# A change to a kernel

A Trainium2 kernel in raw Bass. Each change is traced through the code before it is run; then its result is given, and at the end why.

## The inputs

From the reference program:

~~~python
kernel_name = 'mk_xattn_ffn_d4_seqx_r8_cc85b9'
~~~

The reference program's inputs, by name, type and shape:

~~~text
x: float32 [32, 64, 128]
ctx_1024: float32 [32, 64, 128]
mask_Bx1xSxS2_ik0: int32 [32, 1, 64, 64]
L0_ffn_w1: float32 [512, 128]
L0_ffn_conv_w: float32 [512, 1, 3]
L0_ffn_conv_b: float32 [512]
L0_ffn_w2: float32 [128, 512]
L1_xattn_Wk: float32 [128, 128]
L1_xattn_Wq: float32 [128, 128]
L1_xattn_Wv: float32 [128, 128]
L1_xattn_Wu: float32 [128, 128]
L1_xattn_bu: float32 [128]
L1_ffn_Wg: float32 [128, 8]
L1_ffn_bg: float32 [8]
L1_ffn_W1: float32 [8, 128, 512]
L1_ffn_b1: float32 [8, 512]
L1_ffn_W2: float32 [8, 512, 128]
L1_ffn_b2: float32 [8, 128]
L2_xattn_Wq: float32 [16, 128, 8]
L2_xattn_Wk: float32 [16, 128, 8]
L2_xattn_Wv: float32 [16, 128, 8]
L2_xattn_Wo: float32 [128, 128]
L2_xattn_bo: float32 [128]
L2_ffn_phi: float32 [128, 64, 32]
L2_ffn_W: float32 [64, 128, 128]
L2_ffn_b: float32 [64, 128]
L3_xattn_Wq: float32 [128, 128]
L3_xattn_bq: float32 [128]
L3_xattn_Wk: float32 [128, 128]
L3_xattn_bk: float32 [128]
L3_xattn_Wv: float32 [128, 128]
L3_xattn_bv: float32 [128]
L3_xattn_Wo: float32 [128, 128]
L3_xattn_bo: float32 [128]
L3_ffn_proj_w: float32 [6, 128]
L3_ffn_anchors: float32 [6, 6]
L3_ffn_routing_temp: float32 []
L3_ffn_w1: float32 [6, 128, 64]
L3_ffn_w2: float32 [6, 64, 128]
~~~

## The kernel

This version passes the check below. Parts that the changes do not touch are left out, as marked.

~~~python
from contextlib import ExitStack
import concourse.bass as bass
from concourse import mybir
F32 = mybir.dt.float32
BF16 = mybir.dt.bfloat16
I32 = mybir.dt.int32
ALU = mybir.AluOpType
ACT = mybir.ActivationFunctionType
AX = mybir.AxisListType
B, S, D = 32, 64, 128
N = B * S
T = N // 128
G = 4
TILES = 39
# ... lines 15 to 38 left out
class Norm:
    def __init__(self, nc, core, st, name, banks, by_quarters=False):
        self.nc, self.core, self.banks, self.by_quarters = nc, core, banks, by_quarters
# ... lines 42 to 49 left out
    def variances(self, dve, g):
        dve.wait_ge(self.stats_done, 4 * g + 4)
        for t in range(4 * g, 4 * g + 4):
            last = self.nc.vector.bn_aggr(self.meanvar[:, t, :], self.stats[:, t, :])
        last.then_inc(self.var_done, 1)
    def normalise(self, dve, g):
        nc, x, xn, cols = self.nc, self.core.x, self.core.xn, slice(4 * g, 4 * g + 4)
        dve.wait_ge(self.std_done, g + 1)
        nc.vector.reciprocal(self.rstd[:, cols], self.std[:, cols]).then_inc(self.rstd_done, 1)
        dve.wait_ge(self.rstd_done, g + 1)
        nc.vector.scalar_tensor_tensor(self.shift[:, cols], self.meanvar[:, cols, 0], -1.0, self.rstd[:, cols],
                                       ALU.mult, ALU.mult).then_inc(self.shift_done, 1)
        for t in (4 * g, 4 * g + 1):
            nc.vector.tensor_scalar(xn[:, t, :], x[:, t, :], self.meanvar[:, t, 0:1], self.rstd[:, t:t + 1],
                                    ALU.subtract, ALU.mult).then_inc(self.xn_v, 1)
    def rows(self, g):
# ... lines 66 to 86 left out
    def turn(self, pe, g):
        for k in range(4):
            pe.wait_ge(self.xn_v if k < 2 else self.xn_a, 2 * g + k % 2 + 1)
            last = self.nc.tensor.transpose(self.banks[g][:, 128 * k:128 * k + 128], self.core.xn[:, 4 * g + k, :], self.core.ident[:])
        last.then_inc(self.turned_done, 1)
    def ready(self, pe, g):
        pe.wait_ge(self.xnT_a if g < G // 2 else self.xnT_v, g % 2 + 1)
class Queries:
    def __init__(self, nc, core, st, w, norm, banks, kT, own_values, values, ring):
        self.nc, self.core, self.w, self.norm, self.banks = nc, core, w, norm, banks
        self.kT, self.own_values, self.values, self.ring = kT, own_values, values, ring
        self.qT = core.xn[:].rearrange("p t d -> p (t d)")
        self.q_made, self.q_taken, self.zeroed = (st.sem(f"{w['name']}_{s}") for s in ("q_made", "q_taken", "zeroed"))
    def ask(self, pe, g):
        self.norm.ready(pe, g)
        self.nc.tensor.matmul(self.banks[g], self.w["Wq"][:], self.core.xnT[:, 512 * g:512 * g + 512], start=True, stop=True).then_inc(self.q_made, 1)
    def take_a(self, act, g):
        act.wait_ge(self.q_made, g + 1)
        self.nc.scalar.activation(self.qT[:, 512 * g:512 * g + 512], self.banks[g], ACT.Identity, bias=self.w["bq"][:, 0:1])
    def take_v(self, dve, g):
        dve.wait_ge(self.q_made, g + 1)
        self.nc.vector.tensor_scalar_add(self.qT[:, 512 * g:512 * g + 512], self.banks[g], self.w["bq"][:, 0:1])
    def lay_apart(self, pool):
        nc, T_, DK = self.nc, T, 8
        apart = self.values.rearrange("p (t m b g d) -> p t m b g d", t=T_, m=8, b=2, g=2)
        nc.gpsimd.memset(self.values, 0.0).then_inc(self.zeroed, 1)
        pool.wait_ge(self.zeroed, 1)
        for g in range(2):
            rows = slice(64 * g, 64 * g + 64)
            own = self.own_values[rows].rearrange("p (t b m d) -> p b t m d", b=2, m=8, d=DK)
            for b in range(2):
                nc.gpsimd.tensor_copy(apart[rows, :, :, b, g, :], own[:, b]).then_inc(self.zeroed, 1)
        pool.wait_ge(self.zeroed, 5)
    def clear(self, engine):
        engine.memset(self.values, 0.0).then_inc(self.zeroed, 1)
    def lay(self, g, copy):
        apart = self.values.rearrange("p (t m b g d) -> p t m b g d", t=T, m=8, b=2, g=2)
        rows = slice(64 * g, 64 * g + 64)
        own = self.own_values[rows].rearrange("p (t b m d) -> p b t m d", b=2, m=8, d=8)
        for b in range(2):
            copy(apart[rows, :, :, b, g, :], own[:, b]).then_inc(self.zeroed, 1)
    def spread(self, t):
        return spread_heads(self.nc, self.core, self.kT, self.ring[t % 4], t)
# ... lines 130 to 138 left out
        norm = Norm(nc, core, st, name, [st.ps(f"turned{i}", [128, 512])[:] for i in range(G)])
# ... lines 140 to 183 left out
def warp(nc, core):
# ... lines 185 to 187 left out
    with Step(nc, "warp") as st:
# ... lines 189 to 208 left out
        flat = lambda tile: tile.rearrange("p r s -> p (r s)")
        raw = root
        ahead, behind = slice(64, 96), slice(96, 128)
        spare = flat(dist2[:])
        after = spare[ahead, 0:W]
# ... lines 214 to 234 left out
        core.bit_meanvar = core.gates[:].rearrange("p t e -> p (t e)")[:, 0:2 * T].rearrange("p (t n) -> p t n", n=2)
# ... lines 236 to 242 left out
        sums_done, total_done, mean_done, per_mean_done = (st.sem("sums_done"), st.sem("total_done"), st.sem("mean_done"),
# ... lines 244 to 273 left out
        def _(pool):
# ... lines 275 to 296 left out
            nc.gpsimd.tensor_tensor(whole, table[ahead, R, 1:W], less, ALU.add).then_inc(whole_done, 1)
            nc.gpsimd.tensor_tensor(leaving, core.falling[ahead], slid, ALU.subtract).then_inc(meet_step, 1)
# ... lines 299 to 313 left out
        def _(act):
# ... lines 315 to 326 left out
            nc.scalar.activation(cq.rearrange("p q b k -> p b q k"), ctxT[:].rearrange("p (b q k) -> p b q k", q=4, k=16),
                                 ACT.Copy).then_inc(cq_done, 1)
# ... lines 329 to 331 left out
            for own, q, n in ((quarter(1), 3, 4), (quarter(1), 3, 0), (quarter(3), 2, None)):
                first, last = (0, 4 * S) if n == 4 else (4 * S, R * S) if n == 0 else (0, R * S)
                act.wait_ge(cost_in[q], 16)
                nc.scalar.activation(flat(mine[own])[:, first:last], flat(raw[own])[:, R * S - last:R * S - first][:, ::-1],
                                     ACT.Copy).then_inc(reversed_done, 1)
            act.wait_ge(core.loaded["l1"], core.l1["loads"])
            for g in range(G):
                act.wait_ge(part_done, 2 * g + 1)
                nc.scalar.activation(core.l1_asked[:, g, :, 1], by_head(dist_ps[0]), ACT.Copy).then_inc(v_read, 1)
# ... lines 341 to 344 left out
                nc.scalar.activation(by_head_keys[:, g], by_head(dist_ps[1]), ACT.Copy).then_inc(k_read, 1)
# ... lines 346 to 354 left out
            for g in range(G):
                act.wait_ge(keys_turned, g + 1)
                for i in range(2):
                    rows = slice(64 * i, 64 * i + 64)
# ... lines 359 to 363 left out
            nc.scalar.activation(core.biases[:, 2, :], last_bias, ACT.Copy).then_inc(bias_taken, 1)
# ... lines 365 to 374 left out
        def _(pe):
# ... lines 376 to 396 left out
            nc.tensor.matmul(total, core.ones[:], sums[:], start=True, stop=True).then_inc(total_done, 1)
# ... lines 398 to 411 left out
            def make_early(n, w):
                pe.wait_ge(core.loaded[w["name"]], w["loads"])
                of_parity = w["Wv"][:].rearrange("p (m g d) -> p g m d", g=2, d=8)
                for c in range(8):
                    if n or c >= 2:
                        pe.wait_ge(early_taken, 8 * n + c - 1)
                    bank = moved[2 + c % 2][:].rearrange("p k d -> p (k d)")
# ... lines 419 to 466 left out
        def _(dve):
# ... lines 468 to 488 left out
            dve.wait_ge(total_done, 1)
# ... lines 490 to 558 left out
            nc.vector.tensor_scalar(entries[ahead, 1, R - 1:R], meeting, -1.0, 2.0 * (S - 1), ALU.mult, ALU.add).then_inc(entered, 1)
# ... lines 560 to 596 left out
def bit_ffn(nc, core):
    H, C = 512, 4
    x, xn = core.x, core.xn
    with Step(nc, "bit") as st:
# ... lines 601 to 629 left out
        peak_done, step_done, per_done = st.sem("peak_done"), st.sem("step_done"), st.sem("per_done")
        raised_done, whole_done, scale_done = st.sem("raised_done"), st.sem("whole_done"), st.sem("scale_done")
        wholeT_done, wholeT_taken = st.sem("wholeT_done"), st.sem("wholeT_taken")
        down_done, added = st.sem("down_done"), st.sem("added")
        norm = Norm(nc, core, st, "ln2", [bank[:] for bank in up] + [turned[:].rearrange("p b s -> p (b s)")], True)
# ... lines 635 to 653 left out
        def _(pe):
# ... lines 655 to 681 left out
            def lower_tile(t):
                pe.wait_ge(wholeT_taken, t + 1)
                if t >= 2:
                    pe.wait_ge(added, t - 1)
# ... lines 686 to 718 left out
        def _(act):
            def normalise(g):
                act.wait_ge(shift_done, 2 if g else 1)
                for t in (4 * g + 2, 4 * g + 3):
                    last = nc.scalar.activation(xn[:, t, :], x[:, t, :], ACT.Identity, scale=rstd[:, t:t + 1], bias=shift[:, t:t + 1])
                last.then_inc(xn_a, 1)
            def take_in(g):
                act.wait_ge(turned_done, g + 1)
                mine = slice(8 * g, 8 * g + 8)
                nc.scalar.activation(inT[:, 1, mine, :], turned[:], ACT.Copy).then_inc(inT_done, 1)
                nc.scalar.activation(inT[:, 0, mine, 1:S], turned[:, :, 0:S - 1], ACT.Copy).then_inc(inT_done, 1)
                nc.scalar.activation(inT[:, 2, mine, 0:S - 1], turned[:, :, 1:S], ACT.Copy).then_inc(inT_done, 1)
# ... lines 731 to 735 left out
            def take_out(t):
# ... lines 737 to 739 left out
                nc.scalar.activation(wholeT[t % 2][:], wholeT_ps[t % 2][:], ACT.Copy).then_inc(wholeT_taken, 1)
# ... lines 741 to 771 left out
        def _(dve):
            def normalise(g):
                for t in (4 * g, 4 * g + 1):
                    last = nc.vector.tensor_scalar(xn[:, t, :], x[:, t, :], meanvar[:, t, 0:1], rstd[:, t:t + 1],
                                                   ALU.subtract, ALU.mult)
                last.then_inc(xn_v, 1)
# ... lines 778 to 795 left out
            def measure(t):
                dve.wait_ge(h_done, t + 1)
                own = slice(t, t + 1)
                nc.vector.tensor_reduce(peak[:, own], h[t % 3][:], AX.X, ALU.max, apply_absolute_value=True).then_inc(peak_done, 1)
                dve.wait_ge(peak_done, t + 1)
# ... lines 801 to 812 left out
            def add(t):
                dve.wait_ge(scale_done, t + 1)
                dve.wait_ge(down_done, t + 1)
                nc.vector.scalar_tensor_tensor(x[:, t, :], down[t % 2][:], scale[:, t:t + 1], x[:, t, :], ALU.mult,
                                               ALU.add).then_inc(added, 1)
# ... lines 818 to 840 left out
            for t in range(T + 3):
# ... lines 842 to 847 left out
                if t == T:
                    dve.wait_ge(added, 8)
# ... lines 850 to 853 left out
                if t == T + 1:
                    dve.wait_ge(added, 12)
# ... lines 856 to 863 left out
            dve.wait_ge(added, T)
# ... lines 865 to 874 left out
def attend(nc, core, name, score, value, output, mix_scale, spread, keys, prepared, next_norm, sets=1, loads=(), read=None,
# ... lines 876 to 879 left out
    with Step(nc, name) as st:
# ... lines 881 to 889 left out
        mix = st.ps("mix", [128, 512])
# ... lines 891 to 893 left out
        total_done, inv_done, share_done = st.sem("total_done"), st.sem("inv_done"), st.sem("share_done")
# ... lines 895 to 897 left out
        out_done, added = st.sem("out_done"), st.sem("added")
        both = [bank[:].rearrange("p n s -> p (n s)") for bank in scores]
        norm = Norm(nc, core, st, next_norm, [both[g // 2][:, 512 * (g % 2):512 * (g % 2) + 512] for g in range(G)])
# ... lines 901 to 907 left out
        def _(pool):
            def spread_keys(t):
# ... lines 910 to 915 left out
                spread(keys[t % 4], t).then_inc(keys_done, 1)
# ... lines 917 to 932 left out
        def _(pe):
# ... lines 934 to 940 left out
            def turn(t, j, done, free):
                pe.wait_ge(share_done, t + 1)
                if t:
                    pe.wait_ge(free, t)
                for k in range(4):
                    m = 4 * j + k
                    last = nc.tensor.transpose(turned[j][:, k, :], prob[t % 4][:, 2 * m:2 * m + 2, :], core.ident[:])
                last.then_inc(done, 1)
# ... lines 949 to 958 left out
            def put_out(t):
                pe.wait_ge(mixedT_done, t + 1)
                if t:
                    pe.wait_ge(added, t)
# ... lines 963 to 983 left out
            for g in range(G):
                if g == 3:
                    if not read:
                        pe.wait_ge(added, T)
                        keep_busy(nc, core, spare, 12)
                    norm.turn(pe, 3)
                if read:
                    norm.ready(pe, g)
                    read(pe, g, mix).then_inc(read_done, 1)
        @block.scalar
        def _(act):
# ... lines 995 to 1010 left out
            def take_turned(t, j, ready, done):
# ... lines 1012 to 1014 left out
                nc.scalar.activation(probT[t % 2][:, 4 * j:4 * j + 4, :], turned[j][:], ACT.Copy).then_inc(done, 1)
# ... lines 1016 to 1043 left out
        def _(dve):
# ... lines 1045 to 1053 left out
            def sum_up(t):
                dve.wait_ge(prob_done, t + 1)
                nc.vector.tensor_reduce(total[t % 2][:], prob[t % 4][:], AX.X, ALU.add).then_inc(total_done, 1)
            def invert(t):
                dve.wait_ge(total_done, t + 1)
# ... lines 1059 to 1061 left out
            def add(t):
                dve.wait_ge(out_done, t + 1)
                nc.vector.tensor_tensor(core.x[:, t, :], out[:, 0:128], core.x[:, t, :], ALU.add).then_inc(added, 1)
            for i in R:
# ... lines 1066 to 1079 left out
                if i == T + 1:
                    dve.wait_ge(added, 12)
# ... lines 1082 to 1089 left out
                if i == T + 3:
                    norm.normalise(dve, 1)
                    norm.normalise(dve, 2)
                    dve.wait_ge(added, 15)
                    for t in range(12, 15):
                        norm.statistics(t)
            dve.wait_ge(added, T)
# ... lines 1097 to 1149 left out
def choose_two(nc, st, dve, act_half, done, logits, first, weights, E):
# ... lines 1151 to 1159 left out
    for i, src in enumerate((logits, rest)):
# ... lines 1161 to 1164 left out
        nc.vector.tensor_tensor(equal[:], equal[:], first, ALU.mult).then_inc(step, 1)
# ... lines 1166 to 1191 left out
    core.moe_w1, core.moe_w2 = room("w1", [128, E, F]), room("w2", [128, E, C * D])
    core.sums = room("sums", [128, 2, 128], BF16)
    core.count, core.block_no, core.lane, core.spare_row = room("count", [128, 128]), room("block_no", [128, 2 * T]), room("lane", [128, 1]), room("spare_row", [128, TILES])
    core.moe_in = life.enter_context(nc.semaphore("moe_in"))
# ... lines 1196 to 1198 left out
def moe(nc, core):
    E, F, C, M = 8, 512, 4, 2 * T
    a, x, xn, xnT = core.a, core.x, core.xn, core.xnT
# ... lines 1202 to 1204 left out
    with Step(nc, "expert") as st:
# ... lines 1206 to 1216 left out
        rows = tables[:, 128 * M:128 * M + 2 * TILES * M].rearrange("p (m v j) -> p m v j", m=M, v=2)
# ... lines 1218 to 1245 left out
        flat = lambda bank: bank[:].rearrange("p c s -> p (c s)")
        norm = Norm(nc, core, st, "ln4", [up[0][:], up[1][:], flat(turned[0]), flat(turned[1])])
        values, ring = core.l1_keys[:].rearrange("p g j h k q -> p (g j h k q)"), core.l1_values[:].rearrange("p b q i k -> p (b q i k)")
        core.l2_values, core.l2_ring = values, [ring[:, 1024 * n:1024 * n + 1024] for n in range(4)]
        core.l2_queries = queries = Queries(nc, core, st, core.l2, norm, [bank[:] for bank in moved + down], core.early[:, 0:N],
                                            core.early[:, N:2 * N], values, core.l2_ring)
# ... lines 1252 to 1263 left out
        def _(sp):
            for g in range(G):
                sp.dma_start(rows_dram.rearrange("(t p) d -> p t d", p=128)[:, 4 * g:4 * g + 4, :], xn[:, 4 * g:4 * g + 4, :]).then_inc(stored, 16)
# ... lines 1267 to 1271 left out
        def _(pool):
# ... lines 1273 to 1288 left out
            queries.spread(0).then_inc(first_keys, 1)
# ... lines 1290 to 1292 left out
            pool.wait_ge(queries.zeroed, 1)
            queries.lay(1, nc.gpsimd.tensor_copy)
            pool.wait_ge(queries.zeroed, 5)
        @block.tensor
        def _(pe):
            def turn_taken(i):
# ... lines 1299 to 1340 left out
            experts = []
# ... lines 1342 to 1387 left out
        def _(act):
# ... lines 1389 to 1400 left out
            def take_hidden(i):
# ... lines 1402 to 1404 left out
                nc.scalar.activation(hiddenT[i % 2], turned[i % 2][:], ACT.Copy).then_inc(hiddenT_done, 1)
            def prepare_side(n):
# ... lines 1407 to 1409 left out
                nc.scalar.activation(side(k, t), core.ident[:], ACT.Copy, scale=share[:, 3 - k, t:t + 1]).then_inc(side_done, 1)
# ... lines 1411 to 1418 left out
            act.wait_ge(queries.zeroed, 1)
# ... lines 1420 to 1434 left out
        def _(dve):
# ... lines 1436 to 1441 left out
            first = core.first8[:].unsqueeze(1).broadcast_to([128, T, E])
# ... lines 1443 to 1494 left out
            experts = {}
# ... lines 1496 to 1512 left out
            def give(i):
# ... lines 1514 to 1516 left out
                nc.vector.tensor_tensor(given[i % RING], down[i % 2][:, 0:D],
                                        b2[:, bass.ds(experts[i], 1), :].rearrange("p e d -> p (e d)"), ALU.add).then_inc(given_done, 1)
# ... lines 1519 to 1552 left out
def head_attention(nc, core, name, w, masked, queries, next_norm, **read):
    qT, values = queries.qT, queries.values.rearrange("p (t m w) -> p t m w", t=T, m=8)
    def score(out, keys, t):
        keys = keys.rearrange("p (a b s) -> p a b s", a=8, b=2)
        for r in range(2):
            rows = slice(64 * r, 64 * r + 64)
# ... lines 1559 to 1577 left out
def l3_attention(nc, core):
    E = 6
# ... lines 1580 to 1588 left out
    head_attention(nc, core, "l3", core.l3, False, core.l3_queries, "ln7", read=code_group, on_act=take_codes)
def soft_moe(nc, core):
    a = core.a
    I, SC, P4 = 8, 256, 4
    with Step(nc, "soft") as st:
# ... lines 1594 to 1596 left out
        spread = [core.l3_ring[:].rearrange("p (t s) -> p t s", t=T), st.sb("spread1", [128, T, SC])]
# ... lines 1598 to 1606 left out
        slots = [st.sb(f"slots{n}", [128, 2, 2, SC]) for n in range(3)]
        outs = [st.sb(f"outs{n}", [128, 2, 2, 2, D]) for n in range(3)]
        acc = st.sb("acc", [128, T, D])
        own = st.sb("own", [128, I, T])
        neg = st.sb("neg", [128, I, T])
        gap = st.sb("gap", [128, I, T])
        scale = st.sb("scale", [128, I, T])
        sums = st.sb("sums", [128, I, T])
        token = st.sb("token", [128, 3, T])
        slot_ps = [st.ps(f"slot_ps{h}", [128, 2, SC]) for h in range(2)]
        turn_ps = [st.ps(f"turn_ps{n}", [128, 2, 2, 128]) for n in range(2)]
        expert_ps = [st.ps(f"expert_ps{c}", [128, 2, 2, D]) for c in range(2)]
        mix_ps = st.ps("mix_ps", [128, 4, D])
        swap_ps = st.ps("swap_ps", [128, 2, SC])
        W_in = [st.sem(f"W_in{p}") for p in range(2)]
        logit_done, logit_taken = st.sem("logit_done"), st.sem("logit_taken")
        high_step, tall_done, tall_swapped, peak_done = (st.sem("high_step"), st.sem("tall_done"), st.sem("tall_swapped"),
                                                         st.sem("peak_done"))
# ... lines 1625 to 1627 left out
        total_done, inv_done, share_done = st.sem("total_done"), st.sem("inv_done"), st.sem("share_done")
        turn_done, turn_taken = st.sem("turn_done"), st.sem("turn_taken")
        slot_done, slot_taken = st.sem("slot_done"), st.sem("slot_taken")
        expert_done, expert_taken = st.sem("expert_done"), st.sem("expert_taken")
        mix_done, added = st.sem("mix_done"), st.sem("added")
        token_step, put_done = st.sem("token_step"), st.sem("put_done")
        flat = lambda bank: bank[:].rearrange("p a b -> p (a b)")
        flat4 = lambda bank: bank[:].rearrange("p a b s -> p (a b s)")
        norm = Norm(nc, core, st, "ln6", [flat4(turn_ps[0]), flat4(turn_ps[1]), flat(slot_ps[0]), flat(slot_ps[1])])
        kept = core.l1_asked[:].rearrange("p g h j k q -> p (g h j k q)")
        core.l3_queries = queries = Queries(nc, core, st, core.l3, norm, [flat(swap_ps), flat4(expert_ps[0]), flat4(expert_ps[1]), flat(mix_ps)],
                                            kept[:, 0:N], kept[:, N:2 * N], core.l3_values[:], [core.l3_ring[:, 1024 * n:1024 * n + 1024] for n in range(4)])
# ... lines 1640 to 1645 stand in the diff
                if i >= 2:
                    sp.wait_ge(expert_done, 16 * (i - 1))
                    sp.wait_ge(expert_taken, 16 * (i - 1))
# ... lines 1649 to 1652 left out
        def _(pe):
            def logits(j, k):
# ... lines 1655 to 1658 left out
                elif j >= 2:
                    pe.wait_ge(slot_taken, 8 * (j - 1))
                elif j == 1:
                    pe.wait_ge(logit_taken, 8)
                for tt in range(2):
                    t = 2 * k + tt
                    last = nc.tensor.matmul(slot_ps[k % 2][:, tt, :], core.xnT[:, 128 * t:128 * t + 128],
                                            phi[:, 2 * j:2 * j + 2, :], start=True, stop=True)
                last.then_inc(logit_done, 1)
            def swap_tall(j):
                pe.wait_ge(tall_done, j + 1)
                if j:
                    pe.wait_ge(peak_done, j)
                nc.tensor.matmul(swap_ps[:, 0, :], core.halves[:], tall[:], start=True, stop=True).then_inc(tall_swapped, 1)
            def swap_part(j):
                pe.wait_ge(part_done, j + 1)
                if j:
                    pe.wait_ge(total_done, j)
                nc.tensor.matmul(swap_ps[:, 1, :], core.halves[:], part[:], start=True, stop=True).then_inc(part_swapped, 1)
            def turn(i, k):
# ... lines 1679 to 1684 stand in the diff
                                                   core.ident[:])
                last.then_inc(turn_done, 1)
# ... lines 1687 to 1694 stand in the diff
                        pe.wait_ge(high_step, 7 * i + 14)
                for tt in range(2):
# ... lines 1697 to 1703 stand in the diff
                u = 8 * i + g
                if g == 0 and c == 0:
                    pe.wait_ge(W_in[i % 2], 64 * (i // 2 + 1))
                pe.wait_ge(slot_taken, u + 1)
                if u:
                    pe.wait_ge(expert_taken, 2 * u - 1 + c)
                for h in range(2):
                    for tt in range(2):
                        for j in range(4):
                            last = nc.tensor.matmul(expert_ps[c][32 * j:32 * j + 32, h, tt, :],
                                                    slots[u % 3][:, h, tt, 128 * c + 32 * j:128 * c + 32 * j + 32],
                                                    W[i % 2][:, 4 * c + j, :], start=True, stop=True, tile_position=(0, 32 * j))
                last.then_inc(expert_done, 1)
            def mix(i, g):
# ... lines 1718 to 1729 stand in the diff
            pe.wait_ge(core.loaded["phi"], 16)
            pe.wait_ge(core.loaded["halves"], 16)
            for k in range(8):
# ... lines 1733 to 1738 left out
            turn(0, 0)
            turn(0, 1)
            swap_part(0)
            for k in range(2, 7):
                turn(0, k)
# ... lines 1744 to 1751 stand in the diff
                    logits(i + 1, 0)
                    logits(i + 1, 1)
                if i:
                    mix(i - 1, 7)
                    for k in range(7):
# ... lines 1757 to 1774 stand in the diff
            norm.turn(pe, 1)
            queries.ask(pe, 0)
            norm.turn(pe, 2)
            pe.wait_ge(expert_taken, 16 * I)
            queries.ask(pe, 1)
            norm.turn(pe, 3)
            queries.ask(pe, 2)
            pe.wait_ge(added, 8 * I)
            queries.ask(pe, 3)
        @block.scalar
        def _(act):
            def take_logits(j, k):
# ... lines 1787 to 1789 left out
                nc.scalar.activation(spread[j % 2][:, 2 * k:2 * k + 2, :], slot_ps[k % 2][:], ACT.Copy).then_inc(logit_taken, 1)
            def take_turned(i, k):
                act.wait_ge(turn_done, 8 * i + k + 1)
                nc.scalar.activation(combT[:, :, 2 * k:2 * k + 2, :], turn_ps[k % 2][:], ACT.Copy).then_inc(turn_taken, 1)
            def take_slots(i, g):
                u = 8 * i + g
                act.wait_ge(slot_done, u + 1)
# ... lines 1797 to 1803 stand in the diff
                    act.wait_ge(own_done, 2 * k + 2)
                elif k == 0:
                    act.wait_ge(neg_done, j + 1)
                    act.wait_ge(turn_done, 8 * j)
                for t in range(4 * k, 4 * k + 4):
                    last = nc.scalar.activation(comb[:, t, :], spread[j % 2][:, t, :], ACT.Exp, bias=(neg if j else own)[:, j, t:t + 1],
                                                accum_out=sums[:, j, t:t + 1])
                last.then_inc(comb_done, 1)
            def exp_gap(j):
                act.wait_ge(gap_done, j)
                nc.scalar.activation(scale[:, j, :], gap[:, j, :], ACT.Exp).then_inc(scale_done, 1)
            def exp_spread(j, k):
                act.wait_ge(low_done, 4 * j + k + 1)
                nc.scalar.activation(spread[j % 2][:, quarter(k), :], spread[j % 2][:, quarter(k), :], ACT.Exp).then_inc(exp_done, 1)
            for k in range(8):
                take_logits(0, k)
            exp_comb(0, 0)
            exp_comb(0, 1)
            take_logits(1, 0)
            take_logits(1, 1)
            exp_comb(0, 2)
            exp_spread(0, 0)
            exp_comb(0, 3)
            exp_spread(0, 1)
            take_logits(1, 2)
            take_logits(1, 3)
            exp_spread(0, 2)
            exp_spread(0, 3)
            for k in range(4, 8):
                take_logits(1, k)
            for i in range(I):
                ahead = i + 1 < I
                if i and ahead:
                    take_logits(i + 1, 0)
                    take_logits(i + 1, 1)
                for k in range(7):
# ... lines 1840 to 1858 stand in the diff
                        norm.shift_rows(act, 0)
            norm.deviate(act, 1)
            norm.shift_rows(act, 1)
# ... lines 1862 to 1867 left out
            queries.take_a(act, 0)
            queries.take_a(act, 2)
        @block.gpsimd
        def _(pool):
            def lower(j, k):
                pool.wait_ge(peak_done, j + 1)
                pool.wait_ge(comb_done, 4 * j + k + 1)
                nc.gpsimd.tensor_tensor(spread[j % 2][:, quarter(k), :], spread[j % 2][:, quarter(k), :], wide(peak),
                                        ALU.subtract).then_inc(low_done, 1)
            def share(j, k):
                pool.wait_ge(inv_done, j + 1)
                nc.gpsimd.tensor_tensor(spread[j % 2][:, quarter(k), :], spread[j % 2][:, quarter(k), :], wide(inv),
                                        ALU.mult).then_inc(share_done, 1)
            clear_released(nc, pool)
            for j in range(I):
# ... lines 1883 to 1894 left out
            pool.wait_ge(turn_done, 8 * I)
            queries.lay_apart(pool)
            for t in range(4):
                queries.spread(t)
        @block.vector
        def _(dve):
            def heighten(j, k, own):
                if k == 1:
                    if j:
                        dve.wait_ge(tall_done, j)
                    nc.vector.tensor_tensor(high[:], spread[j % 2][:, 0:2, :], own, ALU.max).then_inc(high_step, 1)
# ... lines 1906 to 1928 left out
            def take_peak(j):
                dve.wait_ge(tall_swapped, j + 1)
                if j:
                    dve.wait_ge(low_done, 4 * j)
                nc.vector.tensor_tensor(peak[:], tall[:], swap_ps[:, 0, :], ALU.max).then_inc(peak_done, 1)
            def lower_first(k):
                dve.wait_ge(peak_done, 1)
                dve.wait_ge(comb_done, k + 1)
                nc.vector.tensor_tensor(spread[0][:, quarter(k), :], spread[0][:, quarter(k), :], wide(peak),
                                        ALU.subtract).then_inc(low_done, 1)
            def share_first():
                dve.wait_ge(inv_done, 1)
                nc.vector.tensor_tensor(spread[0][:, quarter(0), :], spread[0][:, quarter(0), :], wide(inv),
                                        ALU.mult).then_inc(share_done, 1)
            def add_up(j, k):
                dve.wait_ge(exp_done, 4 * j + k + 1)
                for m in range(2):
                    here = spread[j % 2][:, 4 * k + 2 * m:4 * k + 2 * m + 2, :]
                    if k == 0 and m == 0:
                        if j:
                            dve.wait_ge(part_done, j)
                        dve_first.append(here)
                    elif k == 0:
                        nc.vector.tensor_tensor(low[:], dve_first[-1], here, ALU.add).then_inc(sum_step, 1)
                    else:
                        dve.wait_ge(sum_step, 7 * j + 2 * k + m - 1)
                        nc.vector.tensor_tensor(low[:], low[:], here, ALU.add).then_inc(sum_step, 1)
                if k == 3:
                    dve.wait_ge(sum_step, 7 * j + 7)
                    if j:
                        dve.wait_ge(part_swapped, j)
                    nc.vector.tensor_tensor(part[:], low[:, 0, :], low[:, 1, :], ALU.add).then_inc(part_done, 1)
            def invert(j):
                dve.wait_ge(part_swapped, j + 1)
                nc.vector.tensor_tensor(total[:], part[:], swap_ps[:, 1, :], ALU.add).then_inc(total_done, 1)
                dve.wait_ge(total_done, j + 1)
# ... lines 1965 to 1967 left out
            def take_experts(i, g, c):
                u = 8 * i + g
                dve.wait_ge(expert_done, 2 * u + c + 1)
                if u >= 3:
                    dve.wait_ge(mix_done, u - 2)
                nc.vector.tensor_tensor(outs[u % 3][:, c].rearrange("p h t d -> p (h t) d"),
                                        expert_ps[c][:].rearrange("p h t d -> p (h t) d"),
                                        bias[i % 2][:, c, :].unsqueeze(1).broadcast_to([128, 4, D]),
                                        ALU.add).then_inc(expert_taken, 1)
            def add(i, g):
# ... lines 1978 to 1984 stand in the diff
                        dve.wait_ge(added, u)
# ... lines 1986 to 1992 stand in the diff
                dve.wait_ge(scale_done, I - 1)
                nc.vector.tensor_copy(token[:, 0, :], sums[:, 0, :]).then_inc(token_step, 1)
                for j in range(1, I):
# ... lines 1996 to 1999 left out
                dve.wait_ge(token_step, 2 * I - 1)
                nc.vector.reciprocal(token[:, 2, :], token[:, 0, :]).then_inc(token_step, 1)
            def put(g):
                dve.wait_ge(token_step, 2 * I)
                dve.wait_ge(added, 8 * (I - 1) + g + 1)
                for t in (2 * g, 2 * g + 1):
                    nc.vector.scalar_tensor_tensor(core.x[:, t, :], acc[:, t, :], token[:, 2, t:t + 1], core.x[:, t, :],
                                                   ALU.mult, ALU.add).then_inc(put_done, 1)
            def survey_rows(tiles):
                for t in tiles:
                    dve.wait_ge(put_done, t + 1)
                    norm.statistics(t)
# ... lines 2012 to 2015 left out
            take_peak(0)
# ... lines 2017 to 2020 left out
            add_up(0, 0)
            survey(1, 1)
            lower_first(3)
            add_up(0, 1)
            survey(1, 2)
            add_up(0, 2)
            survey(1, 3)
            add_up(0, 3)
            invert(0)
            share_first()
            survey(1, 4)
            survey(1, 5)
# ... lines 2033 to 2040 stand in the diff
                    survey(i + 1, 0)
                    survey(i + 1, 1)
                if i:
                    add(i - 1, 7)
                if i and ahead:
                    for k in range(2, 8):
                        survey(i + 1, k)
# ... lines 2048 to 2082 stand in the diff
            put(6)
            put(7)
            norm.normalise(dve, 2)
            survey_rows(range(12, T))
            norm.variances(dve, 3)
            norm.take_v(dve, 2)
            norm.normalise(dve, 3)
            norm.take_v(dve, 3)
            queries.take_v(dve, 1)
            queries.take_v(dve, 3)
def code_moe(nc, core):
    E, HID, K, P, AHEAD = 6, 64, 6, 3, 12
    x, xnT = core.x, core.xnT
    there = lambda t: 0 <= t < T
    with Step(nc, "codex") as st:
        code, dot, logits = core.code, st.sb("dot", [128, T, E]), st.sb("logits", [128, T, E])
        both = st.sb("both", [128, T, E, K])
# ... lines 2100 to 2109 left out
        down_done, added, stored = st.sem("down_done"), st.sem("added"), st.sem("stored")
# ... lines 2111 to 2113 left out
        def _(sp):
            for g in range(G):
                sp.wait_ge(added, g + 1)
# ... lines 2117 to 2120 left out
        def _(pe):
# ... lines 2122 to 2132 left out
            def lower_tile(t):
                g, k = divmod(t, 4)
                pe.wait_ge(hiddenT_done, t + 1)
                if g >= 2 and k == 0:
                    pe.wait_ge(added, g - 1)
# ... lines 2138 to 2148 left out
        def _(dve):
# ... lines 2150 to 2161 left out
            first = core.first6[:].unsqueeze(1).broadcast_to([128, T, E])
# ... lines 2163 to 2168 left out
            def add(g):
                dve.wait_ge(down_done, 4 * g + 4)
                nc.vector.tensor_tensor(x[:, 4 * g:4 * g + 4, :], down[g % 2][:], x[:, 4 * g:4 * g + 4, :], ALU.add).then_inc(added, 1)
# ... lines 2172 to 2177 left out
        def _(act):
# ... lines 2179 to 2181 left out
            def take(t):
# ... lines 2183 to 2185 left out
                nc.scalar.activation(hiddenT[t % 2][:], turned[t % 2][:, 0:P, :], ACT.Copy).then_inc(hiddenT_done, 1)
# ... lines 2187 to 2198 left out
    core.columns, core.lines, core.falling = (ways[:, S * n:S * n + S] for n in range(3))
    core.batch_of = ways[:, 3 * S:3 * S + 4 * T].rearrange("p (d h t) -> p d h t", d=2, h=2)
    core.tilt = ways[:, 3 * S + 4 * T:]
    load("ways", ways[:], a["ways"])
    core.bit_mean = sb("bit_mean", [128, 2])
    core.tap_w = sb("tap_w", [128, 3, 512])
    core.bit_w2 = sb("bit_w2", [128, 512], BF16)
    core.bias_parts = sb("bias_parts", [65, 512], BF16)
    core.ones16 = sb("ones16", [65, 128], BF16)
    core.bias16 = sb("bias16", [65, 3, D], BF16)
    core.Wg, core.bg = sb("Wg", [128, 8]), sb("bg", [128, 8])
    core.first8, core.gates = sb("first8", [128, 8]), sb("gates", [128, T, 8])
# ... lines 2211 to 2232 left out
    core.head_of = sb("head_of", [128, 8])
    load("head_of", core.head_of[:], a["head_of"])
    core.mask = sb("mask", [128, T, S], I32)
    core.mask_bias = sb("mask_bias", [128, T * S], BF16)
# ... lines 2237 to 2241 left out
    core.parity, core.tile_of = sb("parity", [128, 2]), sb("tile_of", [128, 4])
    load("l1", core.parity[:], a["parity"])
    load("l1", core.tile_of[:], a["tile_of"])
    core.l1_xq = core.xnT[:].rearrange("p (q b k) -> p q b k", q=4, k=16)
    core.code_loads = 16 * 6
    core.code_w, core.code_temp = sb("code_w", [128, 6]), sb("code_temp", [128, 1])
    core.code_w1, core.code_w2 = sb("code_w1", [128, 384]), sb("code_w2", [128, 3, D])
    core.anchors, core.first6 = sb("anchors", [128, 6, 6]), sb("first6", [128, 6])
    core.code_route, core.code = sb("code_route", [128, T, 6]), sb("code", [128, T, 6])
# ... lines 2251 to 2254 left out
    core.halves = sb("halves", [128, 128])
    core.phi = sb("phi", [128, 16, 128])
    load("halves", core.halves[:], a["halves"])
    load("phi", core.phi[:], a["soft_phi"].rearrange("c d s -> d c s"))
def layout(v):
# ... lines 2260 to 2268 left out
    rows = np.asarray(v["ctx_1024"])
# ... lines 2270 to 2332 left out
    core = Core()
# ... lines 2334 to 2336 left out
        core.x = sb("x_tok", [128, T, D])
        core.xflat = core.x[:].rearrange("p t d -> p (t d)")
        core.xn = sb("xn_tok", [128, T, D])
        core.xnT = sb("xnT", [128, N])
        core.ctxT = sb("ctxT", [128, N])
        core.gathered = [life.enter_context(nc.semaphore(f"gathered{r}")) for r in range(8)]
        core.scattered = [life.enter_context(nc.semaphore(f"scattered{r}")) for r in range(8)]
        core.a = a
        core.loaded = {}
# ... lines 2346 to 2352 left out
        core.ident, core.ones, core.eps, core.zero = consts[:, 0:128], consts[:, 128:256], consts[:, 256:257], consts[:, 257:258]
        core.ident16 = consts[:, 258:322].bitcast(BF16)
# ... lines 2355 to 2358 left out
        core.consts_count = 16
        load("ctxT", core.ctxT[:], a["ctxT"])
        prepare(nc, core, sb, load)
        core.kept_life, core.l1_life = ExitStack(), ExitStack()
        core.l1_asked = core.kept_life.enter_context(nc.sbuf_tensor("l1_asked", [128, G, 8, 2, 16, 4], F32))
        core.kept_in = life.enter_context(nc.semaphore("kept_in"))
        core.kept_dram = nc.dram_tensor("kept", [128, 2 * N], F32, kind="Internal").ap()
        core.early = core.l1_life.enter_context(nc.sbuf_tensor("early", [128, 2 * N], F32))
        core.l1_keys = core.l1_life.enter_context(nc.sbuf_tensor("l1_keys", [128, G, 2, 8, 16, 4], F32))
        core.l1_values = core.l1_life.enter_context(nc.sbuf_tensor("l1_values", [128, B, 4, 2, 16], F32))
        named = lambda *names: [entry for entry in loads if entry[2] in [core.loaded[n] for n in names]]
        core.first_loads, core.beside = named("x0", "x1", "x2", "x3", "consts", "ctxT", "ways"), named("l1", "l2", "l3")
        core.late = [entry for entry in loads if entry not in core.first_loads + core.beside]
# ... lines 2372 to 2389 left out
        Step.ended.extend(core.loaded[n].num for n in ("ctx", "bit", "taps", "bias", "biases"))
# ... lines 2391 to 2417 left out
~~~

## The check

Each version is built for the chip and then run in the instruction-level simulator with its race detector on. The run must end, and the outputs must be finite and agree with the reference within bounds. A version can fail by a data race, a semaphore race, a deadlock, NaN or inf, wrong values, a read of memory that it has not written, or a refusal by the build. The simulator fills memory that was never written with NaN and refuses most reads of bytes that still belong to an earlier tile.

## Change 1, to the kernel above

~~~diff
--- before.py
+++ after.py
@@ -1640,6 +1640,7 @@
         block = st.block()
         quarter = lambda k: slice(4 * k, 4 * k + 4)
         wide = lambda v: v[:].unsqueeze(1).broadcast_to([128, 4, SC])
+        filled = [[bank[:] for bank in slot_ps], [bank[:].rearrange("p c t s -> p c (t s)") for bank in turn_ps]]
         @block.sync
         def _(sp):
             for i in range(I):
@@ -1679,6 +1680,8 @@
                 pe.wait_ge(comb_done, 4 * i + k // 2 + 1)
                 if 8 * i + k >= 2:
                     pe.wait_ge(turn_taken, 8 * i + k - 1)
+                if i and k < 2:
+                    pe.wait_ge(slot_taken, 8 * i)
                 for c in range(2):
                     for tt in range(2):
                         last = nc.tensor.transpose(turn_ps[k % 2][:, c, tt, :], comb[:, 2 * k + tt, 128 * c:128 * c + 128],
@@ -1687,8 +1690,10 @@
             def fill_slots(i, g):
                 u = 8 * i + g
                 pe.wait_ge(share_done, 4 * i + g // 2 + 1)
-                if g:
-                    pe.wait_ge(slot_taken, u)
+                if g >= 2:
+                    pe.wait_ge(slot_taken, u - 1)
+                elif g:
+                    pe.wait_ge(turn_taken, 8 * i + 8)
                 else:
                     pe.wait_ge(logit_taken, min(8 * i + 16, 8 * I))
                     if 1 <= i < I - 1:
@@ -1697,7 +1702,7 @@
                     t = 2 * g + tt
                     for h in range(2):
                         rows = slice(64 * h, 64 * h + 64)
-                        last = nc.tensor.matmul(slot_ps[h][:, tt, :], core.xn[rows, t, :], spread[i % 2][rows, t, :],
+                        last = nc.tensor.matmul(filled[g % 2][h][:, tt, :], core.xn[rows, t, :], spread[i % 2][rows, t, :],
                                                 start=True, stop=True)
                 last.then_inc(slot_done, 1)
             def experts(i, g, c):
@@ -1718,12 +1723,12 @@
                 u = 8 * i + g
                 pe.wait_ge(expert_taken, 2 * u + 2)
                 pe.wait_ge(turn_taken, 8 * i + g + 1)
-                if u:
-                    pe.wait_ge(added, u)
+                if u >= 2:
+                    pe.wait_ge(added, u - 1)
                 for tt in range(2):
                     for c in range(2):
                         for j in range(4):
-                            last = nc.tensor.matmul(mix_ps[32 * j:32 * j + 32, tt, :],
+                            last = nc.tensor.matmul(mix_ps[32 * j:32 * j + 32, 2 * (g % 2) + tt, :],
                                                     combT[:, c, 2 * g + tt, 32 * j:32 * j + 32], outs[u % 3][:, c, j // 2, tt, :],
                                                     start=(c == 0), stop=(c == 1), tile_position=(0, 32 * j))
                 last.then_inc(mix_done, 1)
@@ -1744,8 +1749,6 @@
             for i in range(I):
                 ahead = i + 1 < I
                 if i:
-                    experts(i - 1, 7, 0)
-                    experts(i - 1, 7, 1)
                     mix(i - 1, 6)
                     swap_part(i)
                 if i and ahead:
@@ -1757,18 +1760,19 @@
                         if ahead and k + 2 < 8:
                             logits(i + 1, k + 2)
                         turn(i, k)
-                fill_slots(i, 0)
-                turn(i, 7)
-                for g in range(1, 8):
-                    if g == (1 if i else 2) and ahead:
+                for g in range(0, 8, 2):
+                    fill_slots(i, g)
+                    if g == 0:
+                        turn(i, 7)
+                    if g == (0 if i else 2) and ahead:
                         swap_tall(i + 1)
-                    fill_slots(i, g)
-                    experts(i, g - 1, 0)
-                    experts(i, g - 1, 1)
-                    if g >= 2:
+                    fill_slots(i, g + 1)
+                    if g:
                         mix(i, g - 2)
-            experts(I - 1, 7, 0)
-            experts(I - 1, 7, 1)
+                        mix(i, g - 1)
+                    for u in (g, g + 1):
+                        experts(i, u, 0)
+                        experts(i, u, 1)
             mix(I - 1, 6)
             norm.turn(pe, 0)
             mix(I - 1, 7)
@@ -1797,7 +1801,7 @@
                 if u >= 3:
                     act.wait_ge(expert_done, 2 * u - 4)
                 for h in range(2):
-                    last = nc.scalar.activation(slots[u % 3][:, h], slot_ps[h][:], ACT.Copy)
+                    last = nc.scalar.activation(slots[u % 3][:, h], filled[g % 2][h], ACT.Copy)
                 last.then_inc(slot_taken, 1)
             def exp_comb(j, k):
                 if j == 0:
@@ -1840,19 +1844,22 @@
                     if i and ahead and k + 2 < 8:
                         take_logits(i + 1, k + 2)
                     take_turned(i, k)
-                for g in range(8):
+                for g in range(0, 8, 2):
                     take_slots(i, g)
                     if g == 0:
                         take_turned(i, 7)
+                    take_slots(i, g + 1)
                     if ahead:
-                        h = g if i else g - 1
-                        if 0 <= h < 4:
-                            exp_comb(i + 1, h)
-                        if h == 0:
-                            exp_gap(i + 1)
-                        if 2 <= h < 6:
-                            exp_spread(i + 1, h - 2)
-                    elif g == 5:
+                        if g < 4:
+                            exp_comb(i + 1, g)
+                            if g == 0:
+                                exp_gap(i + 1)
+                            exp_comb(i + 1, g + 1)
+                        first = g - 2 if i else g - 4
+                        if first in (0, 2):
+                            exp_spread(i + 1, first)
+                            exp_spread(i + 1, first + 1)
+                    elif g == 4:
                         norm.begin()
                         norm.deviate(act, 0)
                     elif g == 6:
@@ -1978,7 +1985,7 @@
                 u = 8 * i + g
                 dve.wait_ge(mix_done, u + 1)
                 if i == 0:
-                    nc.vector.tensor_copy(acc[:, 2 * g:2 * g + 2, :], mix_ps[:, 0:2, :]).then_inc(added, 1)
+                    nc.vector.tensor_copy(acc[:, 2 * g:2 * g + 2, :], mix_ps[:, 2 * (g % 2):2 * (g % 2) + 2, :]).then_inc(added, 1)
                 else:
                     if g == 0:
                         dve.wait_ge(scale_done, i)
@@ -1986,7 +1993,7 @@
                     for tt in range(2):
                         t = 2 * g + tt
                         last = nc.vector.scalar_tensor_tensor(acc[:, t, :], acc[:, t, :], scale[:, i, t:t + 1],
-                                                              mix_ps[:, tt, :], ALU.mult, ALU.add)
+                                                              mix_ps[:, 2 * (g % 2) + tt, :], ALU.mult, ALU.add)
                     last.then_inc(added, 1)
             def invert_tokens():
                 dve.wait_ge(comb_done, 4 * I)
@@ -2033,8 +2040,6 @@
             for i in range(I):
                 ahead = i + 1 < I
                 if i:
-                    take_experts(i - 1, 7, 0)
-                    take_experts(i - 1, 7, 1)
                     add(i - 1, 6)
                     invert(i)
                 if i and ahead:
@@ -2048,35 +2053,46 @@
                     conclude(i + 1)
                 if not ahead:
                     invert_tokens()
-                for g in range(1, 8):
-                    take_experts(i, g - 1, 0)
-                    if g == (1 if i else 2) and ahead:
+                for g in range(0, 8, 2):
+                    if g:
+                        add(i, g - 2)
+                        add(i, g - 1)
+                    if not ahead and g == 6:
+                        norm.normalise(dve, 0)
+                    take_experts(i, g, 0)
+                    if g == (0 if i else 2) and ahead:
                         take_peak(i + 1)
-                    if i == 0 and g == 1:
+                    if i == 0 and g == 0:
                         survey(1, 6)
                         survey(1, 7)
-                    take_experts(i, g - 1, 1)
-                    if i == 0 and g == 1:
+                    take_experts(i, g, 1)
+                    if i == 0 and g == 0:
                         conclude(1)
-                    if g >= 2:
-                        add(i, g - 2)
-                    if not ahead and g >= 3:
-                        put(g - 3)
-                    if not ahead and g in (4, 6):
-                        survey_rows(range(2 * g - 8, 2 * g - 4))
-                        norm.variances(dve, g // 2 - 2)
-                    if not ahead and g in (5, 7):
-                        norm.normalise(dve, g // 2 - 2)
-                    h = g if i else g - 1
-                    if ahead and h >= 4:
-                        add_up(i + 1, h - 4)
+                    if ahead and g == 6:
+                        add_up(i + 1, 3 if i else 0)
+                    take_experts(i, g + 1, 0)
+                    take_experts(i, g + 1, 1)
+                    if ahead and i and g == 2:
+                        add_up(i + 1, 0)
+                    if ahead and i and g == 4:
+                        add_up(i + 1, 1)
+                        add_up(i + 1, 2)
+                    if not ahead and 2 <= g < 6:
+                        put(g - 2)
+                        put(g - 1)
+                    if not ahead and g == 4:
+                        survey_rows(range(4))
+                        norm.variances(dve, 0)
                 if i == 0:
-                    add_up(1, 3)
-            take_experts(I - 1, 7, 0)
-            take_experts(I - 1, 7, 1)
+                    for k in range(1, 4):
+                        add_up(1, k)
+            put(4)
+            survey_rows(range(4, 8))
+            norm.variances(dve, 1)
             survey_rows(range(8, 10))
             add(I - 1, 6)
             put(5)
+            norm.normalise(dve, 1)
             survey_rows(range(10, 12))
             norm.variances(dve, 2)
             add(I - 1, 7)
~~~

### Trace

1. The diff, hunk by hunk.
   - `filled` is a list of views over `slot_ps` (even g) and `turn_ps` (odd g).
   - `turn(i, k)` gains `slot_taken >= 8i` for i > 0, k < 2.
   - `fill_slots` waits `slot_taken >= u - 1` for g >= 2, `turn_taken >= 8i + 8` for g = 1, and writes `filled[g % 2]`.
   - `mix` waits `added >= u - 1`, and writes columns `2 * (g % 2) + tt` of `mix_ps`.
   - The PE loop goes in pairs: two fills, two mixes, four experts. The experts of group 7 move into their own trip.
   - `take_slots` reads `filled[g % 2][h]`. The ACT loop goes in pairs, with the exponentials regrouped.
   - `add` reads the half `g % 2` of `mix_ps`.
   - The DVE loop goes in pairs, with `add`, `put`, `survey_rows`, `add_up` and `normalise` moved.

2. Shapes. `slot_ps[h]` is [128, 2, 256] fp32, 2048 bytes, one bank. `turn_ps[n]` is [128, 2, 2, 128], also one bank, and its view is [128, 2, 256]. A fill writes `[:, tt, :]`, 256 columns within one bank. `slots[u % 3][:, h]` is [128, 2, 256], as the copy needs. No new memory is allocated. This closes.

3. Is `turn_ps` free when fill (i, 1) writes it? Both banks last held turns 6 and 7. The wait `turn_taken >= 8i + 8` covers turn 7, and ACT issues `take_turned(i, 7)` between `take_slots(i, 0)` and `take_slots(i, 1)`. Fill (i, 3) has u = 8i + 3 and waits `slot_taken >= 8i + 2`, which is take 8i + 1, the reader of the previous odd fill. Turns 0 and 1 of i + 1 wait `slot_taken >= 8(i + 1)`, so take 7 has ended. After the last trip `norm.turn(pe, 0)` writes `turn_ps[0]`; `experts(7, 7, ·)` earlier on PE waited `slot_taken >= 64`. Closed by those waits.

4. Is `slot_ps` free for fill (i, 0)? For i < 7 the `logit_taken` wait covers ACT's takes of logits 6 and 7, and for 1 <= i < 7 the `high_step` wait covers DVE's reads of them. For i = 7 there are no further logits; the last reader is take 8·6 + 6, covered by the new `slot_taken >= 56` in `turn(7, 0)`. Fill 2 waits `slot_taken >= 8i + 1`, the take of fill 0. This holds.

5. Do the rings deadlock or overrun? Take u waits `expert_done >= 2u - 4`: take 5 needs 6, the experts of groups 0 to 2. PE has issued those of groups 2 and 3 before fill 4, so the count arrives. Take 3 needs 2, issued after fill 1. On DVE, `take_experts` of u = 3 waits `mix_done >= 1`, and PE issues mix 0 before experts 2. Mix 1 needs `expert_taken >= 4`, given in DVE's g = 0 pair. For a middle trip, i = 3: mix u = 24 needs `added >= 23`, given by `add(2, 6)` ahead of the loop. Mix u = 25 needs 24, given by `add(2, 7)`. The waits resolve.

6. Does the i = 0 trip lock over the peak? PE issues `swap_tall(1)` at g = 2 after fill 2; it needs `tall_done >= 2`. DVE runs `conclude(1)` at g = 0 after `take_experts(0, 0, 1)`, whose experts PE issued earlier. The body of `conclude` is left out, though its position relative to the takes is printed. ACT's `exp_comb(1, 0)` after take 1 needs `turn_done >= 8`, already issued. `add_up(1, 0)` at DVE g = 6 needs `exp_done >= 5`, issued by ACT at g = 4. No cycle appears.

7. Last trip, i = 7. Does `normalise(dve, 0)` overwrite `core.xn` tiles that fills still read? It follows `add(7, 5)`, which waits `mix_done`; PE issues mix 5 after fills 6 and 7, and the Trainium skill's TensorE page states that matmuls complete in program order. So all fills have ended. ACT's `shift_rows(0)` follows takes 6 and 7. `deviate(act, 0)` at ACT g = 4 needs `variances(0)`, which follows the takes of groups 4 and 5, whose slots ACT already took. `put(4)` raises `put_done` to 10 before `survey_rows(range(8, 10))`; `put(3)` already gave 8 for rows 4 to 7. Holds.

8. The halves of `mix_ps`. The tensor is [128, 4, 128] fp32: 4 · 128 · 4 = 2048 bytes, one bank. Group 0 writes bytes 0 to 1023 of each partition, group 1 bytes 1024 to 2047, over all four 32-partition quadrants (`32 * j`). The old wait, `added >= u`, let mix u begin only after add u - 1 had finished reading. The new wait is `added >= u - 1`, only add u - 2.

9. Question: can PE write the bank while DVE reads it? Take i = 0. PE at g = 2 issues mix 0, whose last matmul raises `mix_done` to 1, then mix 1. Mix 1 has u = 1, so it has no `added` wait; its others are `expert_taken >= 4` and `turn_taken >= 2`. DVE at g = 2 runs `add(0, 0)`, which waits `mix_done >= 1` and copies `mix_ps[:, 0:2, :]`. Nothing orders that copy with the sixteen matmuls of mix 1 into columns 2 and 3. The bytes are disjoint, so values alone would not clash. The bank and the quadrants are the same.

10. The Trainium skill's PSUM page says that a TensorE write and a VectorE read in the same bank × quadrant collide even at disjoint columns, with no arbitration, and that readers mostly get wrong data; guarding must be by bank. Is there another wait between them? For u = 2 and g = 4, mix 2 waits `added >= 1` and mix 3 `added >= 2`: mix 3 is unordered with `add(0, 2)`, as before. The pair recurs every two groups, and mix 7 of a trip is likewise not ordered after add 6. The suspicion does not close; it is an unordered access within one bank.

11. Do other bank pairs clash in this way? Fill 2 into `slot_ps` runs beside take 1 out of `turn_ps`: separate banks. `expert_ps[0]` and `[1]` are separate, guarded by `2u - 1 + c`. `swap_ps` keeps its waits `tall_done`, `peak_done`, `part_done` and `total_done`. No second fault arises there.

12. Weighing: rings, counts and the last-trip order hold. The one fault is the shared bank of `mix_ps`, first met at mix 1 against `add(0, 0)`, with the two back to back on every trip. A checker that compares only bytes would let it through; one that counts PSUM bank conflicts should report it. The forecast is a data race by bank conflict.

Verdict before the run: it fails with a data race (chance of passing: 23 in 100).

### Result

The version failed with a data race.

~~~text
PsumBankConflict: PSUM bank conflict (core 0): DVE READ(soft_mix_ps) and the earlier PE WRITE(soft_mix_ps) both use PSUM bank 6, partitions 0-31, and nothing orders them: the earlier instruction is PE instruction #2332 and engine DVE is only synchronized with PE instructions through #2319.
Prior Instruction I-8876 :  PE Matmult out=[dt.float32@soft_mix_ps_set+384:[[512, 32], [1, 128]]] in=[dt.float32@soft_outs1_set+640:[[1024, 128], [1, 128]], dt.float32@soft_combT_set+2432:[[4096, 128], [1, 32]]] start_tensor_calc=False stop_tensor_calc=True tile_size=(128, 32) tile_position=(0, 0) 
Current Instruction I-14324 : DVE TensorCopy wait:S[soft_mix_done]>=1 out=[dt.float32@soft_acc_set:[[2048, 128], [1, 256]]] in=[dt.float32@soft_mix_ps_set:[[512, 128], [1, 256]]]  update:S[soft_added]++1
~~~

## Trying a fix

Step 9 found it. PE #2332 writes `mix_ps` at +384 from `outs1`: mix 1, c = 1, tt = 1, j = 0. The copy's `mix_done>=1` covers PE only through #2319, mix 0. Repair: order each pair's adds after both mixes; other mixes follow every earlier add.

~~~diff
--- before.py
+++ after.py
@@ -1724,6 +1724,6 @@
                 pe.wait_ge(expert_taken, 2 * u + 2)
                 pe.wait_ge(turn_taken, 8 * i + g + 1)
-                if u >= 2:
-                    pe.wait_ge(added, u - 1)
+                if u and g not in (1, 3, 5):
+                    pe.wait_ge(added, u)
                 for tt in range(2):
                     for c in range(2):
@@ -1984,5 +1984,5 @@
             def add(i, g):
                 u = 8 * i + g
-                dve.wait_ge(mix_done, u + 1)
+                dve.wait_ge(mix_done, u + 2 if g in (0, 2, 4) else u + 1)
                 if i == 0:
                     nc.vector.tensor_copy(acc[:, 2 * g:2 * g + 2, :], mix_ps[:, 2 * (g % 2):2 * (g % 2) + 2, :]).then_inc(added, 1)
~~~

Groups 0 to 5 now alternate whole pairs: two mixes, then two adds. Mix 6 waits for add 5, mix 7 for add 6, and the next group 0 for add 7. The longer DVE wait adds no cycle: mix 1 needs `expert_taken >= 4`, given before `add(0, 0)`. Groups 6 and 7, split by other work, keep single waits. The remaining risk is a fault in the regrouped loops that this one hid. Chance of passing: 85 in 100.

The patched version passed the check.

The run confirms that no bank conflict, race or deadlock remains in the simulator; the patched version was not run on a chip. The patch cures the fault: in groups 0 to 5 both halves are written, then both are read. It gives up overlap between a mix and an add, which one bank does not allow in the same quadrants, but keeps the two mixes of each of these pairs back to back. Groups 6 and 7 take single turns. The two hunks were tested only together.

## Why change 1 failed

The deciding rule, in the message and on the Trainium skill's PSUM page alike, goes by bank and quadrant, not by bytes. Before the change `pe.wait_ge(added, u)` under `if u:` held each mix until the previous add had read the bank. On a chip the results would be harmed if the two overlap: that page reports `PSUM_COLLISION` and wrong reads even at disjoint columns.

The trace in hindsight. Steps 8 to 10 decided it: one bank, all four quadrants, and no `added` wait for u = 1. The doubt in step 12, whether the checker compares only bytes or counts bank conflicts, is settled: this one counts bank and partitions. Steps 6 and 7 rest partly on left-out bodies, `conclude` and `shift_rows`; the first run stopped at the conflict, and the patched version then ran to the end with the regrouped loops in place. Step 11 names no second fault, and none showed.

To carry over. When a change double-buffers a PSUM tile by using its two halves and loosens the wait between producer and consumer, check whether both halves lie in one 2 KiB bank and the accesses share a 32-partition quadrant; there, disjoint columns do not separate the accesses of two different engines, two reads included.
